# A change to a kernel

A Trainium2 kernel in raw Bass. Each change is traced through the code before it is run; then its result is given, and at the end why.

## The inputs

From the reference program:

~~~python
kernel_name = 'mk_xattn_seq_d1_seqx_r4_c5e457'
~~~

The reference program's inputs, by name, type and shape:

~~~text
x: float32 [4, 512, 512]
ctx_2048: float32 [4, 64, 512]
mask_Bx1xSxS2_ff0: float32 [4, 1, 512, 64]
L0_xattn_Wq: float32 [512, 512]
L0_xattn_bq: float32 [512]
L0_xattn_Wk: float32 [512, 128]
L0_xattn_bk: float32 [128]
L0_xattn_Wv: float32 [512, 128]
L0_xattn_bv: float32 [128]
L0_xattn_Wo: float32 [512, 512]
L0_xattn_bo: float32 [512]
L0_xattn_gamma: float32 [512]
L0_xattn_beta: float32 [512]
~~~

## The kernel

This version passes the check below. Parts that the changes do not touch are left out, as marked.

~~~python
from contextlib import ExitStack
import numpy as np
import concourse.bass as bass
from concourse import mybir
ALU = mybir.AluOpType
ACT = mybir.ActivationFunctionType
AX = mybir.AxisListType
F32 = mybir.dt.float32
F32R = mybir.dt.float32r
BF16 = mybir.dt.bfloat16
P = 128
B, L, S, D = 4, 512, 64, 512
NH, KVH = 32, 8
HD = D // NH
NC = D // P
HPC = NH // NC
KPC = KVH // NC
PAIRS = HPC // 2
GRP = NH // KVH
BLK = 32
NB = L // BLK
EPS = 1e-6
SCALE = 0.25
C_ID, C_HEAD = 0, P
C_HALF = C_HEAD + GRP
C_PART = C_HALF + 2
C_EARLY = C_PART + 1
C_MASK, C_SPREAD = C_EARLY, C_EARLY + P
C_MAX = C_SPREAD + NC * P
C_SUM = C_MAX + PAIRS * P
C_ALL = C_SUM + (NC + 2) * BLK
ITEMS = {
# ... lines 33 to 37 left out
BEFORE = len(ITEMS["lead"]) + len(ITEMS["first"])
PER_LOOP = len(ITEMS["loop"])
def item(b, name, part):
    at = ITEMS[part].index(name)
    if part == "lead":
        return at
    if part == "first":
        return len(ITEMS["lead"]) + at
    return PER_LOOP * b - PER_LOOP + BEFORE + at
def bank_of(name, part):
    return item(1, name, part) % 2
def cross_attention(nc, x_t, x_n, ctx_t, mask_t, wq, bq, wk, bk, wv, bv, wo, bo, gamma, beta, consts, out):
    with ExitStack() as ctx:
        def sb(name, shape, dt=F32):
            return ctx.enter_context(nc.sbuf_tensor(name, shape, dt))
        def sem(name):
            return ctx.enter_context(nc.semaphore(name))
        const = sb("const", [P, C_ALL])
        const_r = sb("const_r", [P, C_MAX - C_EARLY], F32R)
        ctx_sb = sb("ctx_sb", [P, NC, B * S])
        wk_sb = sb("wk_sb", [P, NC, P])
# ... lines 59 to 68 left out
        wo_lo = sb("wo_lo", [P, NC, D], F32R)
        xt_raw = sb("xt_raw", [P, NC, L])
        x_hi = sb("x_hi", [P, NC, L], F32R)
        x_lo = sb("x_lo", [P, NC, L], F32R)
        kt = sb("kt", [P, B * S])
        kt_hi = sb("kt_hi", [P, B * S], F32R)
# ... lines 75 to 105 left out
        ps_s = ctx.enter_context(nc.psum_tensor("ps_s", [P, PAIRS, L], F32))
        ps_o = ctx.enter_context(nc.psum_tensor("ps_o", [P, L], F32))
        ps_z = ctx.enter_context(nc.psum_tensor("ps_z", [P, L], F32))
        ps_w = ctx.enter_context(nc.psum_tensor("ps_w", [P, 2, L], F32))
        k_in = sem("k_in")
        early_in = sem("early_in")
        const_in = sem("const_in")
        bk_in = sem("bk_in")
        bq_in = sem("bq_in")
# ... lines 115 to 136 left out
        wo_lo_ready = sem("wo_lo_ready")
        x_hi_ready = sem("x_hi_ready")
        x_lo_ready = sem("x_lo_ready")
        k_ready = sem("k_ready")
        v_ready = sem("v_ready")
# ... lines 142 to 166 left out
        resid_done = sem("resid_done")
        stats_done = sem("stats_done")
        mean_done = sem("mean_done")
        gamma_done = sem("gamma_done")
        eps_done = sem("eps_done")
        rstd_done = sem("rstd_done")
        scaled = sem("scaled")
        y_ready = sem("y_ready")
        end_y_ready = sem("end_y_ready")
        pick = o_hi[:, 0:KVH * P // L, :].rearrange("p c n -> p (c n)")
        block = ctx.enter_context(nc.Block())
        def row(a):
            return a.rearrange("(o n) -> o n", o=1)
        @block.sync
        def _(sp):
            sp.dma_start(ctx_sb[:], ctx_t).then_inc(k_in, 16)
            sp.dma_start(const[:, 0:C_EARLY], consts[:, 0:C_EARLY]).then_inc(early_in, 16)
            sp.dma_start(bk_sb[:], bk).then_inc(bk_in, 16)
            for k in range(NC):
                sp.dma_start(xt_raw[:, k, :], x_t[0, k]).then_inc(x_in[k], 16)
            sp.dma_start(bq_sb[:], bq).then_inc(bq_in, 16)
            sp.dma_start(const[:, C_EARLY:C_ALL], consts[:, C_EARLY:C_ALL]).then_inc(const_in, 16)
            for h in range(2):
                sp.dma_start(mask_raw[h * S:(h + 1) * S, :], mask_t[0]).then_inc(mask_in, 16)
            sp.dma_start(wv_sb[:], wv.rearrange("(k p) n -> p k n", p=P)).then_inc(v_in, 16)
            sp.dma_start(bv_sb[:], row(bv).broadcast_to([P, P])).then_inc(v_in, 16)
            sp.dma_start(bo_sb[:], row(bo).broadcast_to([P, D])).then_inc(vec_in, 16)
            sp.dma_start(gamma_sb[:], row(gamma).broadcast_to([P, D])).then_inc(vec_in, 16)
            sp.dma_start(beta_sb[:], row(beta).broadcast_to([P, D])).then_inc(vec_in, 16)
            for t in range(NC):
                sp.dma_start(res_x[:, t, :], wo[t * P:(t + 1) * P, :]).then_inc(res_in[t], 16)
            def store(bt, t):
                sp.wait_ge(y_ready, 4 * bt + t + 1)
                sp.dma_start(out[bass.ds((bt * NC + t) * P, P), :], y[:, t, :]).then_inc(y_dma[t], 16)
            def load_next(b):
                sp.wait_ge(x_lo_ready, 4 * b + 4)
                for k in range(NC):
                    sp.dma_start(xt_raw[:, k, :], x_t[b + 1, k] if isinstance(b, int) else
                                 x_t[bass.ds(b + 1, 1), k].rearrange("o p n -> (o p) n")).then_inc(x_in[k], 16)
                sp.wait_ge(mask_ready, b + 1)
                for h in range(2):
                    sp.dma_start(mask_raw[h * S:(h + 1) * S, :], mask_t[b + 1] if isinstance(b, int) else
                                 mask_t[bass.ds(b + 1, 1)].rearrange("o p n -> (o p) n")).then_inc(mask_in, 16)
            def tails(b, part):
                if part == "last":
                    sp.wait_ge(x_lo_ready, 4 * b + 4)
                for t in range(NC):
                    if part == "first":
                        sp.wait_ge(wo_lo_ready, t + 1)
                    elif part == "loop":
                        sp.wait_ge(resid_done, 4 * b - 4 + t + 1)
                    place, loaded = (xt_raw, last_x_in) if part == "last" else (res_x, res_in)
                    sp.dma_start(place[:, t, :], x_n[bass.ds((b * NC + t) * P, P), :]).then_inc(loaded[t], 16)
                    if part == "loop":
                        store(b - 1, t)
                if part == "last":
                    for t in range(NC):
                        store(b - 1, t)
            load_next(0)
            tails(0, "first")
            with sp.Fori(1, B - 1) as b:
                load_next(b)
                tails(b, "loop")
            tails(B - 1, "last")
            for t in range(2):
                store(B - 1, t)
            for t in range(2, NC):
                sp.wait_ge(end_y_ready, t - 1)
                sp.dma_start(out[((B - 1) * NC + t) * P:((B - 1) * NC + t + 1) * P, :], y[:, t, :]).then_inc(y_dma[t], 16)
            for t in range(NC):
                sp.wait_ge(y_dma[t], 16 * (B + 1))
        @block.tensor
        def _(pe):
            mm = nc.tensor.matmul
            def q_item(b, c, bank, free=None, halfway=None):
                dst = ps_w[:, bank, :]
                if free:
                    pe.wait_ge(*free)
                for k in range(NC):
                    if halfway and k == 2:
                        halfway()
                    if c == 0:
                        if isinstance(b, int) and b == 0:
                            pe.wait_ge(wq_lo_ready, k + 1)
                        pe.wait_ge(x_lo_ready, 4 * b + k + 1)
                    wh = wq_hi[:, k, c * P:(c + 1) * P]
                    wl = wq_lo[:, k, c * P:(c + 1) * P]
                    mm(dst, wh, x_hi[:, k, :], start=k == 0, stop=False)
                    mm(dst, wh, x_lo[:, k, :], start=False, stop=False)
                    last = mm(dst, wl, x_hi[:, k, :], start=False, stop=k == NC - 1)
                last.then_inc(item_done, 1)
            def spread_item(bt, c, bank, free=None, second=0):
                pe.wait_ge(rsum_ready, bt + 1 + second)
                if free:
                    pe.wait_ge(*free)
                sel = const_r[:, C_SPREAD - C_EARLY + c * P:C_SPREAD - C_EARLY + (c + 1) * P]
                mm(ps_w[:, bank, :], sel, rsum_parts[:, second, :], start=True, stop=True).then_inc(item_done, 1)
            def out_products(dst, c, t, first=True):
                oh = o_hi[:, c, t * P:(t + 1) * P]
                ol = o_lo[:, c, t * P:(t + 1) * P]
                mm(dst, oh, wo_hi[:, c, :], start=first and c == 0, stop=False, skip_group_check=True)
                mm(dst, oh, wo_lo[:, c, :], start=False, stop=False, skip_group_check=True)
                return mm(dst, ol, wo_hi[:, c, :], start=False, stop=c == NC - 1, skip_group_check=True)
            def out_item(bt, t, bank, free=None):
                if free:
                    pe.wait_ge(*free)
                pe.wait_ge(o_lo_ready, 4 * bt + 4)
                for c in range(NC):
                    last = out_products(ps_w[:, bank, :], c, t)
                last.then_inc(item_done, 1)
            def scores(b, c):
# ... lines 278 to 282 left out
                for j in range(PAIRS):
# ... lines 284 to 288 left out
                    mm(ps_s[:, j, :], k_blk[:, 1, kv, g:g + 2, :], q, start=False, stop=False, skip_group_check=True)
                    last = mm(ps_s[:, j, :], const_r[:, C_MASK - C_EARLY:C_MASK - C_EARLY + P], mask_parts[:],
                              start=False, stop=True, skip_group_check=True)
                    if j % 2 == 1:
                        last.then_inc(scores_done, 1)
            def shift(b, c):
                if isinstance(b, int) and b == 0 and c == 0:
                    pe.wait_ge(neg_pick_ready, 1)
                pe.wait_ge(max_ready, 4 * b + c + 1)
                for j in range(PAIRS):
                    last = mm(ps_s[:, j, :], neg_pick[:, j * P:(j + 1) * P], max_rows[:],
                              start=False, stop=True, skip_group_check=True)
                    if j % 2 == 1:
                        last.then_inc(shifted, 1)
            def outputs(b, c):
                i = 4 * b + c
                pe.wait_ge(exp_done, 2 * i + 2)
                if not (isinstance(i, int) and i == 0):
                    pe.wait_ge(o_copied, i)
                if c == 0:
                    pe.wait_ge(v_ready, b + 1)
                for j in range(PAIRS):
                    mm(ps_o[BLK * j:BLK * (j + 1), :], v_blk[:, KPC * c + j // 2, :, :], probs[:, c % 2, j, :],
                       start=True, stop=True)
            def sums(b, c, split=False):
                if c == 0 and isinstance(b, int) and b == 0:
                    pe.wait_ge(v_copied, 2)
                elif c == 0:
                    pe.wait_ge(z_read, b)
                if split and c == 3:
                    pe.wait_ge(z_read, b + 1)
                rows = c + 2 if split and c >= 2 else c
                for j in range(PAIRS):
                    last = mm(ps_z[BLK * j:BLK * (j + 1), :], const[:, C_SUM + rows * BLK:C_SUM + (rows + 1) * BLK],
                              probs[:, c % 2, j, :], start=c == 0 or split and c == 3,
                              stop=c == NC - 1 or split and c == 2, skip_group_check=True)
                last.then_inc(pv_done, 1)
            def shift_with_values(b, c, before, split=False):
                last_step = (b, c - 1) if c else (b - 1, NC - 1)
                if before:
                    outputs(*last_step)
                shift(b, c)
                if not before:
                    outputs(*last_step)
                sums(*last_step, split)
            pe.wait_ge(k_in, 2 * 16)
            for k in range(NC):
                last = mm(ps_o[:, 0:B * S], wk_sb[:, k, :], ctx_sb[:, k, :], start=k == 0, stop=k == NC - 1)
            last.then_inc(kt_done, 1)
            def v_item(b):
                if b == 0:
                    pe.wait_ge(v_in, 2 * 16)
                if b == 2:
                    pe.wait_ge(v_copied, 1)
                for k in range(NC):
                    for h in range(2):
                        last = mm(ps_z[h * S:(h + 1) * S, b * P:(b + 1) * P], ctx_sb[:, k, b * S:(b + 1) * S],
                                  wv_sb[:, k, :], start=k == 0, stop=k == NC - 1)
                last.then_inc(v_done, 1)
            def replicate(half):
                for part, parts in enumerate((kt_hi, kt_lo)):
                    if half == 0:
                        pe.wait_ge(kt_split, part + 1)
                    elif part:
                        pe.wait_ge(rep_copied_d, 1)
                    else:
                        pe.wait_ge(rep_copied_a, 1)
                    for i in range(KVH // 2):
# ... lines 357 to 361 left out
            replicate(0)
            q_item(0, 0, bank_of("Q0", "lead"), halfway=lambda: replicate(1))
            pe.wait_ge(const_rounded, 1)
            pe.wait_ge(rep_copied_a, 2)
            pe.wait_ge(rep_copied_d, 2)
            def pair_of_steps(b, part):
                tail = part == "loop"
                if part == "lead":
                    v_item(0)
                    v_item(1)
                scores(b + 1, 0)
                q_item(b + 1, 1, bank_of("Q1", part), (resid_done, 4 * b - 2) if tail else None)
                if tail:
                    out_item(b - 1, 2, bank_of("O2", part))
                elif part == "lead":
                    v_item(2)
                if part == "lead":
                    shift(b + 1, 0)
                    v_item(3)
                else:
                    shift_with_values(b + 1, 0, before=not tail)
                scores(b + 1, 1)
                q_item(b + 1, 2, bank_of("Q2", part))
                if tail:
                    out_item(b - 1, 3, bank_of("O3", part), (resid_done, 4 * b - 1))
                if not tail:
                    shift_with_values(b + 1, 1, before=True)
                else:
                    shift(b + 1, 1)
                if part == "loop":
                    outputs(b + 1, 0)
                    spread_item(b, 0, bank_of("R0", part), (q_read, 4 * b + 7))
                    spread_item(b, 1, bank_of("R1", part), (resid_done, 4 * b))
                    sums(b + 1, 0)
                elif part == "first":
                    spread_item(b, 0, bank_of("R0", part))
                    spread_item(b, 1, bank_of("R1", part), (q_read, 4 * b + 7))
                if part != "lead":
                    spread_item(b, 2, bank_of("R2", part), (norm_done, 4 * b + 1))
                    spread_item(b, 3, bank_of("R3", part), (norm_done, 4 * b + 2))
            def iteration(b, part):
                tail = part != "first"
                scores(b, 2)
                q_item(b, 3, bank_of("Q3", part), (norm_done, 4 * b - 1) if tail else None)
                if tail:
                    out_item(b - 1, 0, bank_of("O0", part))
                shift_with_values(b, 2, before=not tail)
                scores(b, 3)
                if tail:
                    out_item(b - 1, 1, bank_of("O1", part))
                if part != "last":
                    q_item(b + 1, 0, bank_of("Q0", part), (resid_done, 4 * b - 3) if tail else None)
                else:
                    out_item(b - 1, 2, bank_of("O2", part), (resid_done, 4 * b - 3))
                shift_with_values(b, 3, before=not tail, split=part == "last")
                if part == "last":
                    out_item(b - 1, 3, bank_of("O3", part), (resid_done, 4 * b - 2))
                else:
                    pair_of_steps(b, part)
            pair_of_steps(-1, "lead")
            iteration(0, "first")
            pe.wait_ge(wo_lo_ready, NC)
            with pe.Fori(1, B - 1) as b:
# ... lines 425 to 427 left out
            def start_tile(t):
                pe.wait_ge(res_ready, 4 * b + t + 1)
                mm(ps_s[:, t, :], const[:, C_ID:C_ID + P], xt_raw[:, t, :], start=True, stop=False, skip_group_check=True)
            pe.wait_ge(exp_done, 8 * B)
            start_tile(0)
            outputs(b, 3)
            sums(b, 3, split=True)
            spread_item(b, 0, bank_of("R0", "last"), (resid_done, 4 * b - 1))
            spread_item(b, 1, bank_of("R1", "last"), (resid_done, 4 * b))
# ... lines 437 to 440 left out
            for c in range(NC):
                if c in (0, 3):
                    pe.wait_ge(end_lo_ready, 1 + c // 3)
                else:
                    pe.wait_ge(o_lo_ready, 4 * b + c)
                for t in range(NC):
                    last = out_products(ps_s[:, t, :], c, t, first=False)
                    if c == 3:
                        last.then_inc(last_out_done, 1)
                    if c == 2 and t == 0:
                        spread_item(b, 3, bank_of("R3", "last"), (norm_done, 4 * b + 2), second=1)
        @block.scalar
        def _(act):
# ... lines 454 to 457 left out
            def x_high(b, k):
                act.wait_ge(x_in[k], 16 * (b + 1))
                go(x_hi[:, k, :], xt_raw[:, k, :], ACT.Copy).then_inc(x_hi_ready, 1)
            def mask_round(b):
                act.wait_ge(mask_in, 32 * (b + 1))
                go(mask_parts[0:S, :], mask_raw[0:S, :], ACT.Copy)
                go(mask_rnd[S:P, :], mask_raw[S:P, :], ACT.Copy).then_inc(mask_rounded, 1)
            def q_high(b, c, n, bank):
                act.wait_ge(item_done, n + 1)
                for h in range(2):
                    r = slice(h * 64, h * 64 + 64)
                    go(q_parts[r, c % 2, h, :], ps_w[r, bank, :], ACT.Identity,
                       bias=bq_sb[r, c:c + 1]).then_inc(q_hi_done, 1)
            def exps(b, c):
                for g in range(2):
                    act.wait_ge(shifted, 2 * (4 * b + c) + g + 1)
                    go(probs[:, c % 2, 2 * g:2 * g + 2, :], ps_s[:, 2 * g:2 * g + 2, :], ACT.Exp).then_inc(exp_done, 1)
            def copy_out(b, c, again):
                act.wait_ge(pv_done, 4 * b + c + 1)
                if again:
                    act.wait_ge(o_lo_ready, 4 * b - 4 + c + 1)
                go(o_sb[:, c, :], ps_o[:], ACT.Copy).then_inc(o_copied, 1)
            def rsum_high(b):
                act.wait_ge(z_read, b + 1)
                go(rsum_hi[:, 0, :], rsum[:, 0, :], ACT.Copy).then_inc(rsum_hi_done, 1)
            def o_high(bt, c):
                act.wait_ge(norm_done, 4 * bt + c + 1)
                go(o_hi[:, c, :], o_sb[:, c, :], ACT.Copy).then_inc(o_hi_ready, 1)
            def scale(bt, t):
                act.wait_ge(gamma_done, 4 * bt + t + 1)
                act.wait_ge(rstd_done, 4 * bt + t + 1)
                go(y[:, t, :], y[:, t, :], ACT.Copy, scale=rstd[:, t:t + 1]).then_inc(scaled, 1)
            act.wait_ge(zeroed, 4)
            go(var_eps[:, 0:1], eps[:], ACT.Exp)
            act.wait_ge(early_in, 16)
            go(pick.rearrange("p (h o d) -> p h o d", h=KVH, d=HD),
               const[:, C_ID:C_ID + P].rearrange("p (h o d) -> p h o d", h=KVH, o=1).broadcast_to([P, KVH, P // HD, HD]),
               ACT.Copy).then_inc(pick_ready, 1)
            for k in range(NC):
                x_high(0, k)
            def copy_hi(half):
                act.wait_ge(rep_done, half + 1)
                kv = slice(half * KVH // 2, (half + 1) * KVH // 2)
                go(k_rep[:, :, 0, kv, :].rearrange("p b h s -> p h b s"),
                   ps_s[:, 0:2, :].rearrange("p k (e b s) -> p (k e) b s", e=2, b=B), ACT.Copy).then_inc(rep_copied_a, 1)
            copy_hi(0)
            act.wait_ge(const_in, 16)
            go(const_r[:], const[:, C_EARLY:C_MAX], ACT.Copy).then_inc(const_rounded, 1)
            copy_hi(1)
            mask_round(0)
            act.wait_ge(bq_in, 16)
            q_high(0, 0, item(0, "Q0", "lead"), bank_of("Q0", "lead"))
            go(neg_pick[:], const[:, C_MAX:C_MAX + PAIRS * P], ACT.Copy).then_inc(neg_pick_ready, 1)
            def pair_of_steps(b, part):
                tail = part == "loop"
                q_high(b + 1, 1, item(b, "Q1", part), bank_of("Q1", part))
                exps(b + 1, 0)
                if part != "lead":
                    copy_out(b, 3, again=tail)
                if tail:
                    scale(b - 1, 1)
                if part != "lead":
                    rsum_high(b)
                q_high(b + 1, 2, item(b, "Q2", part), bank_of("Q2", part))
                exps(b + 1, 1)
                if part != "lead":
                    o_high(b, 0)
                    o_high(b, 1)
                copy_out(b + 1, 0, again=part != "lead")
                if tail:
                    scale(b - 1, 2)
                if part != "lead":
                    o_high(b, 2)
                    o_high(b, 3)
                if tail:
                    scale(b - 1, 3)
            def iteration(b, part):
                tail = part != "first"
                q_high(b, 3, item(b, "Q3", part), bank_of("Q3", part))
                exps(b, 2)
                copy_out(b, 1, again=tail)
                if part != "last":
                    for k in range(NC):
                        x_high(b + 1, k)
                    act.wait_ge(scores_done, 8 * b + 8)
                    mask_round(b + 1)
                    q_high(b + 1, 0, item(b, "Q0", part), bank_of("Q0", part))
                exps(b, 3)
                copy_out(b, 2, again=tail)
                if tail:
                    scale(b - 1, 0)
                if part == "first":
                    for k in range(NC):
                        act.wait_ge(res_in[k], 16)
                        go(wo_hi[:, k, :], res_x[:, k, :], ACT.Copy).then_inc(wo_hi_ready, 1)
                if part != "last":
                    pair_of_steps(b, part)
            pair_of_steps(-1, "lead")
            iteration(0, "first")
            with act.Fori(1, B - 1) as b:
                iteration(b, "loop")
# ... lines 559 to 569 left out
        def _(dve):
            v = nc.vector
            def q_low(b, c, bank):
                for h in range(2):
                    r, o = slice(h * 64, h * 64 + 64), slice(64 - h * 64, 128 - h * 64)
                    dve.wait_ge(q_hi_done, 2 * (4 * b + c) + h + 1)
                    last = v.scalar_tensor_tensor(q_parts[o, c % 2, h, :], ps_w[r, bank, :], bq_sb[r, c:c + 1],
                                                  q_parts[r, c % 2, h, :].bitcast(F32), ALU.add, ALU.subtract)
                last.then_inc(q_read, 1)
            def maxima(b, c, tile=None):
                i = 4 * b + c
                cols = max_cols[:, :, 0:3 * PAIRS].rearrange("p n (j e) -> p j n e", e=3)
                for g in range(2):
                    dve.wait_ge(scores_done, 2 * i + g + 1)
                    if tile and g == 0:
                        dve.wait_ge(stats_done, 4 * tile[0] + tile[1] + 1)
                    v.tensor_reduce(blk_max[:, 2 * g:2 * g + 2, :], ps_s[:, 2 * g:2 * g + 2, :].rearrange(
                        "p j (n r) -> p j n r", r=BLK), AX.X, ALU.max, apply_transpose=True).then_inc(max_done, 1)
                    if tile and g == 0:
                        mean_of(tile[1])
                dve.wait_ge(max_done, 2 * i + 2)
                for h in range(2):
                    last = v.tensor_copy(oth_max[64 * h:64 * h + 32, :, :], blk_max[64 * h + 32:64 * h + 64, :, :])
                last.then_inc(oth_copied, 1)
                dve.wait_ge(oth_copied, i + 1)
                v.tensor_tensor(tok_max[:], blk_max[:], oth_max[:], ALU.max)
                v.tensor_tensor(cols[:, :, :, 0], blk_max[:], oth_max[:], ALU.max).then_inc(max_top_done, 1)
                dve.wait_ge(max_top_done, i + 1)
                v.tensor_tensor(max_rest[:], tok_max[:], cols[:, :, :, 0], ALU.subtract)
                v.tensor_tensor(cols[:, :, :, 1], tok_max[:], cols[:, :, :, 0], ALU.subtract).then_inc(max_mid_done, 1)
                dve.wait_ge(max_mid_done, i + 1)
                v.tensor_tensor(cols[:, :, :, 2], max_rest[:], cols[:, :, :, 1], ALU.subtract).then_inc(max_low_done, 1)
                dve.wait_ge(max_low_done, i + 1)
                v.transpose(max_rows[:], max_cols[:].rearrange("p n e -> p (n e)")).then_inc(max_ready, 1)
            def mask_low(b):
                dve.wait_ge(mask_rounded, b + 1)
                v.tensor_tensor(mask_parts[S:P, :], mask_raw[S:P, :], mask_rnd[S:P, :].bitcast(F32),
                                ALU.subtract).then_inc(mask_ready, 1)
            def reciprocals(b, tile=None, chunks=NC, second=0):
                dve.wait_ge(pv_done, 4 * b + chunks)
                if tile:
                    dve.wait_ge(stats_done, 4 * tile[0] + tile[1] + 1)
                v.reciprocal(rsum[:, second, :], ps_z[:]).then_inc(z_read, 1)
                if tile:
                    mean_of(tile[1])
            def round_reciprocals(b, second):
                dve.wait_ge(z_read, b + 1 + second)
                v.tensor_copy(rsum_hi[:, second, :], rsum[:, second, :]).then_inc(rsum_hi_done, 1)
            def split_reciprocals(b, second=0):
                dve.wait_ge(rsum_hi_done, b + 1 + second)
                v.scalar_tensor_tensor(rsum_parts[:, second, :], rsum_hi[:, second, :].bitcast(F32),
                                       const[:, C_PART:C_PART + 1], rsum[:, second, :],
                                       ALU.mult, ALU.add).then_inc(rsum_ready, 1)
            def end_low(b, c):
                dve.wait_ge(o_hi_ready, 4 * b + c + 1)
                v.tensor_tensor(o_lo[:, c, :], o_sb[:, c, :], o_hi[:, c, :].bitcast(F32), ALU.subtract).then_inc(end_lo_ready, 1)
            def normalise(b, c, part, tile=None):
                dve.wait_ge(item_done, item(b, f"R{c}", part) + 1)
                dve.wait_ge(o_copied, 4 * b + c + 1)
                if tile:
                    dve.wait_ge(stats_done, 4 * tile[0] + tile[1] + 1)
                v.tensor_tensor(o_sb[:, c, :], ps_w[:, bank_of(f"R{c}", part), :], o_sb[:, c, :],
                                ALU.mult).then_inc(norm_done, 1)
                if tile:
                    mean_of(tile[1])
            def residual(bt, t, part, tile=None):
                dve.wait_ge(item_done, item(bt + 1, f"O{t}", part) + 1)
                dve.wait_ge(res_ready, 4 * bt + t + 1)
                dve.wait_ge(y_dma[t], 16 * (bt + 1))
                if tile:
                    dve.wait_ge(stats_done, 4 * tile[0] + tile[1] + 1)
                v.tensor_tensor(y[:, t, :], ps_w[:, bank_of(f"O{t}", part), :], res_x[:, t, :], ALU.add).then_inc(resid_done, 1)
                if tile:
                    mean_of(tile[1])
            def statistics(bt, t):
                dve.wait_ge(resid_done, 4 * bt + t + 1)
                v.bn_stats(stats[:, t, :], y[:, t, :]).then_inc(stats_done, 1)
            def mean_of(t):
                v.bn_aggr(mean_var[:, t, :], stats[:, t, :]).then_inc(mean_done, 1)
            def times_gamma(bt, t, src=y):
                dve.wait_ge(mean_done, 4 * bt + t + 1)
                if src is not y:
                    dve.wait_ge(y_dma[t], 16 * (bt + 1))
                v.scalar_tensor_tensor(y[:, t, :], src[:, t, :], mean_var[:, t, 0:1], gamma_sb[:],
                                       ALU.subtract, ALU.mult).then_inc(gamma_done, 1)
            def wq_split(k):
                dve.wait_ge(y_dma[k], 16)
                v.tensor_copy(wq_hi[:, k, :], y[:, k, :]).then_inc(wq_hi_ready, 1)
                dve.wait_ge(wq_hi_ready, k + 1)
                v.tensor_tensor(wq_lo[:, k, :], y[:, k, :], wq_hi[:, k, :].bitcast(F32), ALU.subtract).then_inc(wq_lo_ready, 1)
            def copy_lo(half):
                dve.wait_ge(rep_done, half + 1)
                kv = slice(half * KVH // 2, (half + 1) * KVH // 2)
                v.tensor_copy(k_rep[:, :, 1, kv, :].rearrange("p b h s -> p h b s"),
                              ps_s[:, 2:4, :].rearrange("p k (e b s) -> p (k e) b s", e=2, b=B)).then_inc(rep_copied_d, 1)
            def v_copy(half):
                dve.wait_ge(v_done, 2 * half + 2)
                b = slice(2 * half, 2 * half + 2)
                v.tensor_tensor(v_rows[:, b, :], ps_z[:].rearrange("p (b n) -> p b n", b=B)[:, b, :],
                                bv_sb[:].rearrange("p (o n) -> p o n", o=1).broadcast_to([P, 2, P]), ALU.add).then_inc(v_copied, 1)
            wq_split(0)
            wq_split(1)
            dve.wait_ge(bk_in, 16)
            dve.wait_ge(kt_done, 1)
            v.tensor_scalar(kt[:], ps_o[:, 0:B * S], bk_sb[:], SCALE, ALU.add, ALU.mult).then_inc(kt_added, 1)
            dve.wait_ge(kt_added, 1)
            v.tensor_copy(kt_hi[:], kt[:]).then_inc(kt_split, 1)
            dve.wait_ge(kt_split, 1)
            v.tensor_tensor(kt_lo[:], kt[:], kt_hi[:].bitcast(F32), ALU.subtract).then_inc(kt_split, 1)
            wq_split(2)
            copy_lo(0)
            wq_split(3)
            copy_lo(1)
            dve.wait_ge(zeroed, 2)
            mask_low(0)
            q_low(0, 0, bank_of("Q0", "lead"))
            def pair_of_steps(b, part):
                tail = part == "loop"
                if part == "lead":
                    dve.wait_ge(v_in, 2 * 16)
                    v_copy(0)
                maxima(b + 1, 0, (b - 1, 1) if tail else None)
                q_low(b + 1, 1, bank_of("Q1", part))
                if part == "lead":
                    v_copy(1)
                if tail:
                    times_gamma(b - 1, 1)
                    residual(b - 1, 2, part)
                    statistics(b - 1, 2)
                if part != "lead":
                    reciprocals(b, (b - 1, 2) if tail else None)
                maxima(b + 1, 1)
                if part != "lead":
                    split_reciprocals(b)
                q_low(b + 1, 2, bank_of("Q2", part))
                if tail:
                    residual(b - 1, 3, part)
                if part != "lead":
                    normalise(b, 0, part)
                if tail:
                    statistics(b - 1, 3)
                if part != "lead":
                    normalise(b, 1, part)
                if tail:
                    times_gamma(b - 1, 2)
                if part != "lead":
                    normalise(b, 2, part, (b - 1, 3) if tail else None)
                    normalise(b, 3, part)
                if tail:
                    times_gamma(b - 1, 3)
            def iteration(b, part):
                tail = part != "first"
                maxima(b, 2)
                q_low(b, 3, bank_of("Q3", part))
                if tail:
                    residual(b - 1, 0, part)
                    statistics(b - 1, 0)
                maxima(b, 3, (b - 1, 0) if tail else None)
                if part == "first":
                    for k in (2, 3):
                        dve.wait_ge(x_hi_ready, 4 * b + 4 + k + 1)
                        dve.wait_ge(x_lo_ready, 4 * b + 4 + k)
                        v.tensor_tensor(x_lo[:, k, :], xt_raw[:, k, :], x_hi[:, k, :].bitcast(F32),
                                        ALU.subtract).then_inc(x_lo_ready, 1)
                if part != "last":
                    mask_low(b + 1)
                if tail:
                    residual(b - 1, 1, part)
                    times_gamma(b - 1, 0)
                if part != "last":
                    q_low(b + 1, 0, bank_of("Q0", part))
                if tail:
                    statistics(b - 1, 1)
                if part != "last":
                    pair_of_steps(b, part)
            pair_of_steps(-1, "lead")
            iteration(0, "first")
            with dve.Fori(1, B - 1) as b:
                iteration(b, "loop")
            iteration(B - 1, "last")
            b = B - 1
            reciprocals(b, (b - 1, 1), chunks=3)
            round_reciprocals(b, 0)
            split_reciprocals(b, 0)
            residual(b - 1, 2, "last")
            residual(b - 1, 3, "last")
            normalise(b, 0, "last")
            normalise(b, 1, "last")
            end_low(b, 0)
            statistics(b - 1, 2)
            normalise(b, 2, "last", (b - 1, 2))
            statistics(b - 1, 3)
            reciprocals(b, (b - 1, 3), second=1)
            round_reciprocals(b, 1)
            split_reciprocals(b, 1)
            times_gamma(b - 1, 1)
            normalise(b, 3, "last")
            times_gamma(b - 1, 2)
            end_low(b, 3)
            times_gamma(b - 1, 3)
            for t in range(NC):
                dve.wait_ge(last_out_done, t + 1)
                if t:
                    dve.wait_ge(stats_done, 4 * b + t)
                v.bn_stats(stats[:, t, :], ps_s[:, t, :]).then_inc(stats_done, 1)
                if t:
                    mean_of(t - 1)
                    times_gamma(b, t - 1, src=ps_s)
            dve.wait_ge(stats_done, 4 * b + 4)
            mean_of(3)
            times_gamma(b, 3, src=ps_s)
            for t in (2, 3):
                dve.wait_ge(scaled, 4 * b + t + 1)
                v.tensor_tensor(y[:, t, :], y[:, t, :], beta_sb[:], ALU.add).then_inc(end_y_ready, 1)
        @block.gpsimd
        def _(pool):
            gp = nc.gpsimd
            def k_blocks(b, c):
                kv = slice(KPC * c, KPC * (c + 1))
                head = const[:, C_HEAD:C_HEAD + GRP].rearrange("p (o g r) -> p o g r", o=1, r=1).broadcast_to([P, KPC, GRP, S])
                for part in range(2):
                    src = k_rep[:, b, part, kv, :] if isinstance(b, int) else \
                        k_rep[:, bass.ds(b, 1), part, kv, :].rearrange("p o h s -> p (o h) s")
                    last = gp.tensor_tensor(k_blk[:, part, kv, :, :],
                                            src.rearrange("p h (o s) -> p h o s", o=1).broadcast_to([P, KPC, GRP, S]),
                                            head, ALU.mult)
                last.then_inc(k_ready, 1)
            def v_blocks(b):
                src = v_rows[:, b, :] if isinstance(b, int) else v_rows[:, bass.ds(b, 1), :].rearrange("p o n -> p (o n)")
                half = const[:, C_HALF:C_HALF + 2].rearrange("p (o h r) -> p o h r", o=1, r=1).broadcast_to([P, KVH, 2, HD])
                gp.tensor_tensor(v_blk[:], src.rearrange("p (k o d) -> p k o d", k=KVH, o=1).broadcast_to([P, KVH, 2, HD]),
                                 half, ALU.mult).then_inc(v_ready, 1)
            def x_low(b, k):
                pool.wait_ge(x_hi_ready, 4 * b + k + 1)
                gp.tensor_tensor(x_lo[:, k, :], xt_raw[:, k, :], x_hi[:, k, :].bitcast(F32), ALU.subtract).then_inc(x_lo_ready, 1)
            def o_low(bt, c):
                pool.wait_ge(o_hi_ready, 4 * bt + c + 1)
                gp.tensor_tensor(o_lo[:, c, :], o_sb[:, c, :], o_hi[:, c, :].bitcast(F32), ALU.subtract).then_inc(o_lo_ready, 1)
            def add_bo(bt, t, place=res_x):
                if place is res_x:
                    pool.wait_ge(res_in[t], 16 * (bt + 2))
                else:
                    pool.wait_ge(last_x_in[t], 16)
                gp.tensor_tensor(place[:, t, :], place[:, t, :], bo_sb[:], ALU.add).then_inc(res_ready, 1)
            def inv_std(bt, t):
                m = 4 * bt + t + 1
                pool.wait_ge(mean_done, m)
                gp.tensor_tensor(var_eps[:, t:t + 1], mean_var[:, t, 1:2], eps[:], ALU.add).then_inc(eps_done, 1)
                pool.wait_ge(eps_done, m)
                gp.tensor_tensor(rstd[:, t:t + 1], var_eps[:, t:t + 1], neg_half[:], ALU.pow).then_inc(rstd_done, 1)
            def add_beta(bt, t):
                pool.wait_ge(scaled, 4 * bt + t + 1)
                gp.tensor_tensor(y[:, t, :], y[:, t, :], beta_sb[:], ALU.add).then_inc(y_ready, 1)
# ... lines 823 to 840 left out
            def blocks(b, c):
                pool.wait_ge(scores_done, 8 * b + 2 * c + 2)
                k_blocks(b + 1, c)
            def pair_of_steps(b, part):
                tail = part == "loop"
                blocks(b, 2)
                if tail:
                    inv_std(b - 1, 1)
                    add_beta(b - 1, 1)
                pool.wait_ge(pv_done, 4 * b + 4)
                v_blocks(b + 1)
                if tail:
                    inv_std(b - 1, 2)
                blocks(b, 3)
                o_low(b, 0)
                if tail:
                    inv_std(b - 1, 3)
                for c in range(1, NC):
                    o_low(b, c)
                if tail:
                    add_beta(b - 1, 2)
                    add_beta(b - 1, 3)
            def iteration(b, part):
                tail = part != "first"
                if tail:
                    add_bo(b - 1, 0)
                    add_bo(b - 1, 1)
                if part != "last":
                    blocks(b, 0)
                if part != "last":
                    for k in range(NC if tail else 2):
                        x_low(b + 1, k)
                    blocks(b, 1)
                if tail:
                    add_bo(b - 1, 2)
                    add_bo(b - 1, 3)
                    inv_std(b - 1, 0)
                if part == "last":
                    for t in range(NC):
                        add_bo(b, t, xt_raw)
                if tail:
                    add_beta(b - 1, 0)
                else:
                    for k in range(NC):
                        pool.wait_ge(wo_hi_ready, k + 1)
                        gp.tensor_tensor(wo_lo[:, k, :], res_x[:, k, :], wo_hi[:, k, :].bitcast(F32),
                                         ALU.subtract).then_inc(wo_lo_ready, 1)
                if part != "last":
                    pair_of_steps(b, part)
            iteration(0, "first")
            with pool.Fori(1, B - 1) as b:
                iteration(b, "loop")
            iteration(B - 1, "last")
            b = B - 1
            inv_std(b - 1, 1)
            o_low(b, 1)
            inv_std(b - 1, 2)
            o_low(b, 2)
            inv_std(b - 1, 3)
            for t in (1, 2, 3):
                add_beta(b - 1, t)
            inv_std(b, 0)
            inv_std(b, 1)
            add_beta(b, 0)
            inv_std(b, 2)
            add_beta(b, 1)
            inv_std(b, 3)
def constants():
    c = np.zeros((P, C_ALL), np.float32)
    r = np.arange(P)
    c[r, C_ID + r] = 1
    for j in range(PAIRS):
        for h in range(2):
            for part in range(3):
                c[64 * h + 3 * j + part, C_MAX + j * P + 64 * h:C_MAX + j * P + 64 * (h + 1)] = -1
    for part in range(2):
        for h in range(2):
            c[part * S + np.arange(S), C_MASK + h * S + np.arange(S)] = 1
    for chunk in range(NC):
        for pair in range(PAIRS):
            for h in range(2):
                row, col = BLK * pair + 2 * chunk + h, BLK * pair + HD * h
                for part in range(2):
                    c[row + HPC * part, C_SPREAD + chunk * P + col:C_SPREAD + chunk * P + col + HD] = 1
        for m in range(BLK):
            head = slice(S * (m % 2), S * (m % 2 + 1))
            if m % 8 // 2 == chunk:
                c[head, C_SUM + chunk * BLK + m] = 1
            if m % 8 // 2 >= NC - 2:
                c[head, C_SUM + NC * BLK + m] = 1
            c[head, C_SUM + (NC + 1) * BLK + m] = 1
    for g in range(GRP):
        c[:, C_HEAD + g] = (r % 64) // HD == g
    c[:, C_PART] = np.where(r % BLK // HPC == 1, -1, 0)
    for h in range(2):
        c[:, C_HALF + h] = r // S == h
    return c
def kernel(x, ctx_2048, mask_Bx1xSxS2_ff0, L0_xattn_Wq, L0_xattn_bq, L0_xattn_Wk, L0_xattn_bk, L0_xattn_Wv,
# ... lines 939 to 942 left out
    arrays = {
# ... lines 944 to 956 left out
        "beta": np.asarray(L0_xattn_beta),
        "consts": constants(),
    }
    arrays = {name: np.ascontiguousarray(a) for name, a in arrays.items()}
    nc = bacc.Bacc("TRN2", target_bir_lowering=False, num_devices=1)
    args = {name: nc.dram_tensor(name, a.shape, mybir.dt.from_np(a.dtype), kind="ExternalInput").ap()
            for name, a in arrays.items()}
    out = nc.dram_tensor("out", (B * L, D), F32, kind="ExternalOutput").ap()
# ... lines 965 to 968 left out
~~~

## The check

Each version is built for the chip and then run in the instruction-level simulator with its race detector on. The run must end, and the outputs must be finite and agree with the reference within bounds. A version can fail by a data race, a semaphore race, a deadlock, NaN or inf, wrong values, a read of memory that it has not written, or a refusal by the build. The simulator fills memory that was never written with NaN and refuses most reads of bytes that still belong to an earlier tile.

## Change 1, to the kernel above

~~~diff
--- before.py
+++ after.py
@@ -185,9 +185,9 @@
             for k in range(NC):
                 sp.dma_start(xt_raw[:, k, :], x_t[0, k]).then_inc(x_in[k], 16)
             sp.dma_start(bq_sb[:], bq).then_inc(bq_in, 16)
-            sp.dma_start(const[:, C_EARLY:C_ALL], consts[:, C_EARLY:C_ALL]).then_inc(const_in, 16)
             for h in range(2):
                 sp.dma_start(mask_raw[h * S:(h + 1) * S, :], mask_t[0]).then_inc(mask_in, 16)
+            sp.dma_start(const[:, C_EARLY:C_ALL], consts[:, C_EARLY:C_ALL]).then_inc(const_in, 16)
             sp.dma_start(wv_sb[:], wv.rearrange("(k p) n -> p k n", p=P)).then_inc(v_in, 16)
             sp.dma_start(bv_sb[:], row(bv).broadcast_to([P, P])).then_inc(v_in, 16)
             sp.dma_start(bo_sb[:], row(bo).broadcast_to([P, D])).then_inc(vec_in, 16)
@@ -228,10 +228,9 @@
                 load_next(b)
                 tails(b, "loop")
             tails(B - 1, "last")
-            for t in range(2):
-                store(B - 1, t)
-            for t in range(2, NC):
-                sp.wait_ge(end_y_ready, t - 1)
+            store(B - 1, 0)
+            for t in range(1, NC):
+                sp.wait_ge(end_y_ready, t)
                 sp.dma_start(out[((B - 1) * NC + t) * P:((B - 1) * NC + t + 1) * P, :], y[:, t, :]).then_inc(y_dma[t], 16)
             for t in range(NC):
                 sp.wait_ge(y_dma[t], 16 * (B + 1))
@@ -390,9 +389,9 @@
                     shift(b + 1, 1)
                 if part == "loop":
                     outputs(b + 1, 0)
+                    sums(b + 1, 0)
                     spread_item(b, 0, bank_of("R0", part), (q_read, 4 * b + 7))
                     spread_item(b, 1, bank_of("R1", part), (resid_done, 4 * b))
-                    sums(b + 1, 0)
                 elif part == "first":
                     spread_item(b, 0, bank_of("R0", part))
                     spread_item(b, 1, bank_of("R1", part), (q_read, 4 * b + 7))
@@ -501,10 +500,10 @@
                 go(k_rep[:, :, 0, kv, :].rearrange("p b h s -> p h b s"),
                    ps_s[:, 0:2, :].rearrange("p k (e b s) -> p (k e) b s", e=2, b=B), ACT.Copy).then_inc(rep_copied_a, 1)
             copy_hi(0)
+            mask_round(0)
             act.wait_ge(const_in, 16)
             go(const_r[:], const[:, C_EARLY:C_MAX], ACT.Copy).then_inc(const_rounded, 1)
             copy_hi(1)
-            mask_round(0)
             act.wait_ge(bq_in, 16)
             q_high(0, 0, item(0, "Q0", "lead"), bank_of("Q0", "lead"))
             go(neg_pick[:], const[:, C_MAX:C_MAX + PAIRS * P], ACT.Copy).then_inc(neg_pick_ready, 1)
@@ -679,9 +678,9 @@
             wq_split(2)
             copy_lo(0)
             wq_split(3)
+            mask_low(0)
             copy_lo(1)
             dve.wait_ge(zeroed, 2)
-            mask_low(0)
             q_low(0, 0, bank_of("Q0", "lead"))
             def pair_of_steps(b, part):
                 tail = part == "loop"
@@ -706,11 +705,9 @@
                     residual(b - 1, 3, part)
                 if part != "lead":
                     normalise(b, 0, part)
+                    normalise(b, 1, part)
                 if tail:
                     statistics(b - 1, 3)
-                if part != "lead":
-                    normalise(b, 1, part)
-                if tail:
                     times_gamma(b - 1, 2)
                 if part != "lead":
                     normalise(b, 2, part, (b - 1, 3) if tail else None)
@@ -725,12 +722,6 @@
                     residual(b - 1, 0, part)
                     statistics(b - 1, 0)
                 maxima(b, 3, (b - 1, 0) if tail else None)
-                if part == "first":
-                    for k in (2, 3):
-                        dve.wait_ge(x_hi_ready, 4 * b + 4 + k + 1)
-                        dve.wait_ge(x_lo_ready, 4 * b + 4 + k)
-                        v.tensor_tensor(x_lo[:, k, :], xt_raw[:, k, :], x_hi[:, k, :].bitcast(F32),
-                                        ALU.subtract).then_inc(x_lo_ready, 1)
                 if part != "last":
                     mask_low(b + 1)
                 if tail:
@@ -756,16 +747,18 @@
             normalise(b, 0, "last")
             normalise(b, 1, "last")
             end_low(b, 0)
+            reciprocals(b, second=1)
+            round_reciprocals(b, 1)
+            normalise(b, 2, "last")
+            split_reciprocals(b, 1)
             statistics(b - 1, 2)
-            normalise(b, 2, "last", (b - 1, 2))
+            times_gamma(b - 1, 1)
+            normalise(b, 3, "last", (b - 1, 2))
             statistics(b - 1, 3)
-            reciprocals(b, (b - 1, 3), second=1)
-            round_reciprocals(b, 1)
-            split_reciprocals(b, 1)
-            times_gamma(b - 1, 1)
-            normalise(b, 3, "last")
+            dve.wait_ge(stats_done, 4 * b)
+            end_low(b, 3)
+            mean_of(3)
             times_gamma(b - 1, 2)
-            end_low(b, 3)
             times_gamma(b - 1, 3)
             for t in range(NC):
                 dve.wait_ge(last_out_done, t + 1)
@@ -778,7 +771,7 @@
             dve.wait_ge(stats_done, 4 * b + 4)
             mean_of(3)
             times_gamma(b, 3, src=ps_s)
-            for t in (2, 3):
+            for t in (1, 2, 3):
                 dve.wait_ge(scaled, 4 * b + t + 1)
                 v.tensor_tensor(y[:, t, :], y[:, t, :], beta_sb[:], ALU.add).then_inc(end_y_ready, 1)
         @block.gpsimd
@@ -868,7 +861,7 @@
                 if part != "last":
                     blocks(b, 0)
                 if part != "last":
-                    for k in range(NC if tail else 2):
+                    for k in range(NC):
                         x_low(b + 1, k)
                     blocks(b, 1)
                 if tail:
@@ -894,8 +887,8 @@
             b = B - 1
             inv_std(b - 1, 1)
             o_low(b, 1)
+            o_low(b, 2)
             inv_std(b - 1, 2)
-            o_low(b, 2)
             inv_std(b - 1, 3)
             for t in (1, 2, 3):
                 add_beta(b - 1, t)
@@ -903,7 +896,6 @@
             inv_std(b, 1)
             add_beta(b, 0)
             inv_std(b, 2)
-            add_beta(b, 1)
             inv_std(b, 3)
 def constants():
     c = np.zeros((P, C_ALL), np.float32)
~~~

### Trace

1. Hunks in order.
 - SP: the two mask_raw loads (mask_in) go before the late const load (const_in).
 - SP end: tile 1 of the last batch is stored behind end_y_ready instead of y_ready.
 - PE loop: sums(b+1,0) (ps_z, pv_done) goes before spreads R0 and R1 (ps_w).
 - ACT: mask_round(0) goes before the const_in wait.
 - DVE: mask_low(0) goes before copy_lo(1) and the zeroed wait.
 - DVE loop: normalise(b,1) goes before statistics(b-1,3).
 - DVE first: the x_lo k=2,3 block goes; the pool now does all four.
 - DVE end: reciprocals(second=1), normalise 2 and 3, the statistics, end_low(b,3) and mean_of(3) are reordered.
 - DVE adds beta for t=1; the pool drops add_beta(b,1).
 - Pool end: o_low(b,2) goes before inv_std(b-1,2).

2. Mask start. Could mask_low(0) run before its bytes exist? It waits mask_rounded 1, which follows `act.wait_ge(mask_in, 32)`, two loads of 16. mask_parts rows 0:64 come from ACT and 64:128 from DVE. As for the passed zeroed wait, ACT waits zeroed 4 before everything that leads to mask_rounded, so DVE inherits it. The DVE wait for 2 still precedes q_low and maxima.

3. Mask start, cycle? DVE waits for ACT past copy_hi(0), which needs rep_done 1, which needs kt_split 2, issued earlier on DVE. PE's q_item(0,0) needs wq_lo_ready 4 (wq_split(3), before mask_low) and replicate(1) needs rep_copied_d 1 (copy_lo(0), also before). copy_lo(1) comes later and ACT does not need it before mask_round. No cycle. const_rounded still follows const_in, and PE's use of C_SUM and C_SPREAD follows const_rounded.

4. x_lo in the first iteration. Pool: blocks(0,0), then x_low(1,k) waiting x_hi_ready 5, 6, 7, 8. ACT raises those after exps(0,2) and copy_out(0,1), which need only batch-0 work. x_lo_ready becomes 5..8, all from one engine. Overwrite of x_lo while PE reads it? ACT's x_high(1,k) follows q_high(0,3), whose item_done wait covers the last q item of batch 0. SP load_next(1) waits x_lo_ready 8. The removed DVE waits guarded only the removed block; mask_low(1) has its own mask_rounded 2. blocks(0,1) waits scores_done 4, already reachable.

5. sums moved. For b=1, sums(2,0) waits z_read 2, raised by reciprocals(1), which waits pv_done 8 from sums(1,3) in shift_with_values(2,0), earlier on PE. So ps_z is read before it is overwritten, with no reliance on the spread's rsum_ready wait. For b=2: z_read 3, pv_done 12. Then pv_done 4b+5 releases copy_out(b+1,0) earlier; that copy also waits o_lo_ready 4b+1, so o_sb chunk 0 is free. outputs(b+1,0) precedes sums, and the Trainium skill's TensorE page says matmuls complete in program order, so ps_o is complete. Probs slot 0 is rewritten by exps(b+1,2), after a later shift.

6. normalise(b,1) earlier. R1 waits resid_done 4b; residual(b-1,3) raises exactly 4b and stands before normalise(b,0). R0 waits q_read 4b+7, from q_low(b+1,2), earlier too. R2 waits norm_done 4b+1, R3 4b+2. statistics(b-1,3) still precedes normalise(b,2,(b-1,3)), which waits stats_done 4b. Counts agree for b=1 and b=2.

7. DVE end, b=3. The first reciprocals waits pv_done 15 and stats_done 10, giving z_read 4 and mean_done 10. round gives rsum_hi_done 4, split gives rsum_ready 4. Residuals give resid_done 12; normalises 0 and 1 give norm_done 14. end_low(3,0) gives end_lo_ready 1. New: reciprocals waits pv_done 16, from sums(3,3), which PE issued before R0 on z_read 4; z_read 5, rsum_hi_done 5. normalise(3,2), then split gives rsum_ready 5. Statistics 2 gives stats_done 11; times_gamma(2,1) needs mean_done 10, held. normalise(3,3,(2,2)) needs stats_done 11, then mean_done 11. Statistics 3 gives 12, mean_of(3) gives mean_done 12; gammas need 11 and 12. All counts fit.

8. Does R3 still come? PE issues it after c=2, t=0, needing rsum_ready 5, norm_done 14 and o_lo_ready 14. mean_of(2) now sits behind R3. With the former pool order, inv_std(2,2) ahead of o_low(3,2) would close a cycle; the diff moves o_low(3,2) before it, waiting only o_hi_ready 15. No cycle there.

9. end_low(3,3) now precedes times_gamma(2,2) and waits o_hi_ready 16. Could ACT wait on gamma_done 11 before o_high(3,3)? The ACT end is in left-out lines 559-569. An order with scale(2,2) ahead of o_high(3,3) would hang; nothing printed shows it.

10. mean_var reuse. mean_of(2) for batch 3 overwrites what inv_std(2,2) reads, and that read is no longer before o_low(3,2), so last_out_done does not cover it. Which wait does? At t=2 DVE runs times_gamma(3,1), waiting y_dma[1] 64, the store of (2,1), behind y_ready 10 from add_beta(2,1). The pool issues that after inv_std(2,2) and inv_std(2,3), each with its own eps_done wait after reading mean_var. mean_of(2) comes at t=3, later. Tile 3 is covered likewise. Tile 1: inv_std(2,1) precedes o_low(3,1). Ordered.

11. Beta and stores. y_ready reaches 12 + 1 = 13; store(3,0) waits 13. end_y_ready takes 1, 2, 3 for tiles 1, 2, 3 and SP waits `end_y_ready, t`. DVE waits scaled 14 before tile 1. y_dma ends at 80 = 16*(B+1). rstd for inv_std(3,1) is rewritten after add_beta(2,1) saw scaled. beta_sb was already read on DVE for tiles 2 and 3, and its arrival reaches DVE through the pool chain that used it.

12. Weighing: no fault is shown. The riskiest new access is the batch-3 mean_of(2) write against inv_std(2,2), closed by `dve.wait_ge(y_dma[t], 16 * (bt + 1))` in times_gamma(3,1). The remaining doubt is the hidden ACT tail against end_low(3,3), a possible hang. The forecast is a pass.

Verdict before the run: it passes the check (chance of passing: 86 in 100).

### Result

The version passed the check.

## Why change 1 passed

A near version deadlocked:

~~~text
DeadlockException: Deadlock detected!
simulate(): machine quiescent with 24 timeline(s) still parked — deadlock:
  core 0 I-1098: parked on SemWait { wait: SyncWait { sync_type: semaphore, id: 166, ant_name: Some("o_lo_ready"), wait_mode: sem_ge_imm, wait_value: Some(14), wait_reg: None }, receive_overhead_ns: 29 }
  core 0 I-1432: parked on SemWait { wait: SyncWait { sync_type: semaphore, id: 164, ant_name: Some("norm_done"), wait_mode: sem_ge_imm, wait_value: Some(16), wait_reg: None }, receive_overhead_ns: 8 }
[cut]
~~~

From that version to this one:

~~~diff
--- before.py
+++ after.py
@@ -888,6 +888,6 @@
             inv_std(b - 1, 1)
             o_low(b, 1)
+            o_low(b, 2)
             inv_std(b - 1, 2)
-            o_low(b, 2)
             inv_std(b - 1, 3)
             for t in (1, 2, 3):
~~~

The easiest place to break was the end of the pool stream. This change moves tile 2's `mean_of` into `normalise(b, 3, "last", (b - 1, 2))`, so it comes after the wait for item R3. PE issues R3 at `c == 2 and t == 0`, behind `pe.wait_ge(o_lo_ready, 4 * b + c)`, which is 14 for b = 3. `o_low(b, 1)` brings the semaphore to 13 and `o_low(b, 2)` to 14. The version that passes runs `o_low(b, 2)` before `inv_std(b - 1, 2)`.

In the near version `inv_std(b - 1, 2)` comes first and waits `mean_done` 11. That increment needs R3, R3 needs `o_lo_ready` 14, and 14 needs the blocked pool. The message shows I-1098 parked on `o_lo_ready` 14, likely PE at c = 2. It also shows I-1432 parked on `norm_done` 16, likely ACT's `o_high` of chunk 3, since normalise 3 never ran.

The earlier kernel could keep the old pool order because `normalise(b, 2, "last", (b - 1, 2))` ran `mean_of(2)` after R2, before R3. The rule comes from the code's wait graph: no increment may depend on its own waiter. The message confirms it.

On a chip. No chip run of this version is shown, and a pass in the simulator leaves that open.

The trace in hindsight. The forecast was right. Step 8 decided it: it named the cycle of the near version, `inv_std(2,2)` ahead of `o_low(3,2)`, and the recount gives `o_lo_ready` 14 and `mean_done` 11 as two of the blocked waits. Step 10's `y_dma[1]` value of 64 also recounts: one weight load and three stores. Step 9 rested on left-out ACT lines; the pass settles its doubt about a hang at `end_low(3,3)`. Step 12 ranked the `mean_var` overwrite as the riskiest access, while the near run shows the pool order of step 8 to be the tight place.

To carry over. When a reordering moves an increment behind a later cross-engine item, follow that item's waits back to every engine that waits for the increment, and check that each such engine issues what the item needs before its own wait.
